# A change to a kernel

A Trainium2 kernel in raw Bass. Each change is traced through the code before it is run; then its result is given, and at the end why.

## The inputs

From the reference program:

~~~python
kernel_name = 'mk_seq_postln_d1_jaxref_r8_8416f4'
_drawn_inputs = setup_inputs
def setup_inputs(seed: int=0):
    np.random.seed(seed)
    _w = jnp.asarray
    def _L0_attn_setup():
        import jax, jax.numpy as jnp
        import numpy as np
        INFTY_APPROX = 1e+30
        ROTARY_BASE = 10000.0
        D_HEAD = 128
        def rope(x, base=ROTARY_BASE):
            *_, length, width = x.shape
            half = width // 2
            positions = jnp.arange(length)[:, None].astype(jnp.float32)
            ang_freqs = jnp.power(base, -jnp.arange(half) / half)[None, :]
            radians = positions * ang_freqs
            cos = jnp.cos(radians).astype(x.dtype)[None, None]
            sin = jnp.sin(radians).astype(x.dtype)[None, None]
            even, odd = jnp.split(x, 2, axis=-1)
            return jnp.concatenate([even * cos - odd * sin, even * sin + odd * cos], axis=-1)
        key = jax.random.key(seed)
        ks = jax.random.split(key, 5)
        B, T, M, H, D = (2, 256, 128, 8, D_HEAD)
        x = jax.random.normal(ks[0], (B, T, M), dtype=jnp.float32)
        scale = M ** (-0.5)
        wq = jax.random.normal(ks[1], (M, H, D), dtype=jnp.float32) * scale
        wk = jax.random.normal(ks[2], (M, H, D), dtype=jnp.float32) * scale
        wv = jax.random.normal(ks[3], (M, H, D), dtype=jnp.float32) * scale
        wo = jax.random.normal(ks[4], (H, D, M), dtype=jnp.float32) * scale
        return {'x': x, 'wq': wq, 'wk': wk, 'wv': wv, 'wo': wo}
    _L0_attn_in = _L0_attn_setup()
    def _L0_ffn_setup():
        import jax, jax.numpy as jnp
        import numpy as np
        EPS = 1e-12
        def rms_norm(t, gamma):
            n = jnp.maximum(jnp.linalg.norm(t, axis=-1, keepdims=True), EPS)
            scale = jnp.sqrt(jnp.asarray(t.shape[-1], t.dtype))
            return t / n * scale * gamma
        key = jax.random.key(seed)
        ks = jax.random.split(key, 4)
        b, s, d = (4, 512, 128)
        e, t = (8, 64)
        hidden = 4 * d
        return {'x': jax.random.normal(ks[0], (b, s, d), dtype=jnp.float32), 'gamma_x': jnp.ones((d,), dtype=jnp.float32), 'gamma_slot': jnp.ones((d,), dtype=jnp.float32), 'slot_embeds': jax.random.normal(ks[1], (e, t, d), dtype=jnp.float32), 'w1': jax.random.normal(ks[2], (d, hidden), dtype=jnp.float32) * (1.0 / np.sqrt(d)), 'w2': jax.random.normal(ks[3], (hidden, d), dtype=jnp.float32) * (1.0 / np.sqrt(hidden))}
    _L0_ffn_in = _L0_ffn_setup()
    _d = {'L0_attn_x': _L0_attn_in['x'], 'L0_attn_wq': _L0_attn_in['wq'], 'L0_attn_wk': _L0_attn_in['wk'], 'L0_attn_wv': _L0_attn_in['wv'], 'L0_attn_wo': _L0_attn_in['wo'], 'L0_ffn_gamma_x': _L0_ffn_in['gamma_x'], 'L0_ffn_gamma_slot': _L0_ffn_in['gamma_slot'], 'L0_ffn_slot_embeds': _L0_ffn_in['slot_embeds'], 'L0_ffn_w1': _L0_ffn_in['w1'], 'L0_ffn_w2': _L0_ffn_in['w2']}
    _x0 = _d['L0_attn_x']
    _d['L0_attn_x'] = jax.random.normal(jax.random.fold_in(jax.random.key(seed), 1), (8, 1024, 128), dtype=_x0.dtype)
    del _x0
    return _d
def setup_inputs(seed=0):
    import zlib
    import numpy as np
    out = dict(_drawn_inputs(seed))
    spreads = {'L0_ffn_gamma_x': (1.0, 0.2), 'L0_ffn_gamma_slot': (1.0, 0.2)}
    factors = {}
    for name, (base, spread) in spreads.items():
        noise = np.random.default_rng([zlib.crc32(name.encode()), seed]).standard_normal(out[name].shape)
        drawn = base * np.exp(spread * noise) if base else spread * noise
        out[name] = jnp.asarray(drawn.astype(out[name].dtype))
    for name, factor in factors.items():
        out[name] = (out[name] * factor).astype(out[name].dtype)
    return out
~~~

## The kernel

This version passes the check below. Parts that the changes do not touch are left out, as marked.

~~~python
from contextlib import ExitStack
import numpy as np
import concourse.bass as bass
from concourse import mybir
P = 128
BANK = 512
ALU = mybir.AluOpType
ACT = mybir.ActivationFunctionType
AX = mybir.AxisListType
F32 = mybir.dt.float32
F32R = mybir.dt.float32r
BF16 = mybir.dt.bfloat16
# ... lines 13 to 16 left out
WQ_HI, WQ_LO, WK_HI, WK_LO = range(4)
# ... lines 18 to 24 left out
    def sem(self, name):
        return self.ctx.enter_context(self.nc.semaphore(name))
def matmul_split(pe, out, stat_hi, stat_lo, mov_hi, mov_lo, start, stop):
    pe.matmul(out, stat_hi, mov_hi, start=start, stop=False, skip_group_check=True)
    pe.matmul(out, stat_hi, mov_lo, start=False, stop=False, skip_group_check=True)
    return pe.matmul(out, stat_lo, mov_hi, start=False, stop=stop, skip_group_check=True)
def f32(ap):
    return ap.bitcast(F32)
class Kept:
    def __init__(self, s, H, T, N, F):
        NT, D = T // P, P
# ... lines 36 to 38 left out
        self.x_t = [s.sb(f"x_t{i}", [P, 2, T], F32R) for i in range(2)]
        self.rope = s.sb("rope", [P, 2, T], F32)
        self.unrot = [s.sb(f"unrot_{n}", [P, T], F32) for n in "qk"]
        self.rot = [s.sb(f"rot_{n}", [P, T], F32) for n in "qk"]
        self.swapped = [s.sb(f"swapped_{n}", [P, T], F32) for n in "qk"]
# ... lines 44 to 85 left out
    half = D // 2
# ... lines 87 to 105 left out
FIRST_HEADS = 2
class Head:
    def __init__(self, loop, at, heads):
        self.loop, self.at, self.heads = loop, at, heads
        self.par, self.no = at % 2, at % 8
    def step(self, by):
        return Head(self.loop, self.at + by, self.heads)
    def number(self):
        return self.loop * 16 + self.at
    def batch(self):
        return self.loop * 2 + self.at // 8
    def live(self, first=0, end=0):
        return not isinstance(self.loop, int) or first <= self.number() < self.heads + end
    def made(self):
        return self.number() + 1
    def turns(self, name):
        return (self.number() + TURN_FILLS[name][1]) * NB_TURN + (TURN_FILLS[name][0] + 1 - TURNS_OF_NO_HEAD)
def attention_block(nc, x, x_cols, wq, wk, wv, wo, rope_c, rope_s, gamma_x, gamma_slot, slots, w1, kept, y_t, inv_rows):
    B, T, M = x.shape
    H = wq.shape[1]
    NT = T // P
    D = P
    heads = B * H
    assert NT == 8 and H == 8 and B % 2 == 0
    with ExitStack() as ctx:
# ... lines 131 to 133 left out
        unrot, rot, swapped, y_head, y_sum, ident = (kept.unrot, kept.rot, kept.swapped, kept.y_head, kept.y_sum,
# ... lines 135 to 137 left out
        pt_split = s.sb("pt_split", [P, 2, 4, BANK], F32R)
# ... lines 139 to 143 left out
        causal = s.sb("causal", [P, T], BF16)
        ps_slot = s.ps("ps_slot", [P, 2, T])
        ps_turn = s.ps("ps_turn", [P, 2, BANK])
# ... lines 147 to 152 stand in the diff
        w_landed = {n: s.sem(f"w_landed_{n}") for n in "qkvo"}
# ... lines 154 to 159 stand in the diff
        maxed = {t: s.sem(f"maxed{t}") for t in TILES}
        exped = {t: s.sem(f"exped{t}") for t in TILES}
        turned, turn_hi, turn_lo = s.sem("turned"), s.sem("turn_hi"), s.sem("turn_lo")
        raw_made = [s.sem(f"raw_made_{n}") for n in "qk"]
        cos_made = [s.sem(f"cos_made_{n}") for n in "qk"]
        swap_landed = [s.sem(f"swap_landed_{n}") for n in "qk"]
        sin_made = [s.sem(f"sin_made_{n}") for n in "qk"]
        rotated = [s.sem(f"rotated_{n}") for n in "qk"]
        hi_made = [s.sem(f"hi_made_{n}") for n in "qk"]
        lo_made = [s.sem(f"lo_made_{n}") for n in "qk"]
        v_hi, v_lo = s.sem("v_hi"), s.sem("v_lo")
# ... lines 171 to 182 left out
        def is_step(head, number):
            return isinstance(head.loop, int) and head.number() == number
        token_slot, se_slot = ps_slot[:, (heads - 1) % 2, :], ps_slot[:, (heads + 1) % 2, 0:BANK]
# ... lines 186 to 196 stand in the diff
            return slot(name, head)[:, at:at + WIDTH[t]]
        def probs_tile(t):
            return probs[:, PROBS_AT[t]:PROBS_AT[t] + WIDTH[t]]
        def turn_bank(name, head):
            return ps_turn[:, TURN_FILLS[name][0] % 2, :]
        def turn_views(name, head, part):
            at = TURN_AT.get(name, 0)
            for t, j0, j1 in TURN_FILLS[name][2:]:
                c = (t % 4) * P
                src = turn_bank(name, head)[:, at:at + (j1 - j0) * P].rearrange("p (j c) -> p j c", c=P)
                buf = pt_low if t < 4 else pt_split if j0 == 0 else pt_high
# ... lines 208 to 221 left out
        def loads_x(head, half=0):
            return head.no == X_STEP + half and head.live() and head.batch() + 1 < B
        def half_cols(half):
            return slice(half * BANK, (half + 1) * BANK)
        def wvo_part(part):
            return kept.wvo[:, part, :, :].rearrange("p h m -> p (h m)")
        both_y = ps_y[:, :, :].rearrange("p g c -> p (g c)")
        both_turn = ps_turn[:, :, :].rearrange("p g c -> p (g c)")
# ... lines 230 to 233 left out
        def _(sp):
            def load_x(batch):
                sp.dma_start(kept.x_raw[:, :], x_cols[batch, :, :]).then_inc(x_landed, 16)
            def swap(which, head):
                if not head.live():
                    return
                sp.wait_ge(raw_made[which], head.made() * (2 - which))
                if head.step(-1).live():
                    sp.wait_ge(rotated[which], head.step(-1).made())
                for half in range(2):
                    sp.dma_start(swapped[which][64 * half:64 * half + 64, :],
                                 unrot[which][64 - 64 * half:128 - 64 * half, :]).then_inc(swap_landed[which], 16)
# ... lines 246 to 265 left out
            def step(head):
                before, after = head.step(-1), head.step(1)
                swap(1, after)
                store_inv(before)
                swap(0, after)
                store_y(head.step(-2))
                if loads_x(head.step(2)):
                    load_x(head.step(2).batch() + 1)
                spread_inv(before)
                if is_step(head, heads - 3):
# ... lines 276 to 284 stand in the diff
                    sp.dma_start(kept.w1_raw, w1).then_inc(small_landed, 16)
                    sp.dma_start(kept.gammas[:, 0:1], gamma_x.rearrange("(p a) -> p a", a=1)).then_inc(small_landed, 16)
                    sp.dma_start(kept.gammas[:, 1:2], gamma_slot.rearrange("(p a) -> p a", a=1)).then_inc(small_landed, 16)
            for half in range(2):
                sp.dma_start(kept.x_raw[:, half_cols(half)], x_cols[0, :, half_cols(half)])\
# ... lines 290 to 298 stand in the diff
            pool.memset(kept.minus_half[:, :], -0.5).then_inc(consts, 1)
            pool.memset(ident[:, :], 0.0).then_inc(consts, 1)
# ... lines 301 to 306 left out
            def mul_cos_k(head):
                if not head.live():
                    return
                if head.step(-1).live():
                    pool.wait_ge(lo_made[1], head.step(-1).made())
                pool.wait_ge(raw_made[1], head.made())
                pool.tensor_tensor(rot[1][:, :], unrot[1][:, :], kept.rope[:, 0, :], ALU.mult).then_inc(cos_made[1], 1)
# ... lines 314 to 320 stand in the diff
                if not head.live():
                    return
                pool.wait_ge(cos_made[which], head.made() * (2 - which))
                pool.wait_ge(sin_made[which], head.made())
                pool.tensor_tensor(rot[which][:, :], rot[which][:, :], swapped[which][:, :],
                                   ALU.add).then_inc(rotated[which], 1)
            def split_lo(which, head):
# ... lines 328 to 331 left out
                pool.tensor_tensor(out[:, 1, :], rot[which][:, :], f32(out[:, 0, :]), ALU.subtract)\
                    .then_inc(lo_made[which], 1)
            def add_y(head):
                if not head.live():
                    return
                if head.no == 0:
# ... lines 338 to 341 left out
                    pool.tensor_scalar(y_sum[:, :], y_head[:, :], 1.0, 1.0, ALU.mult, ALU.mult).then_inc(y_added, 1)
# ... lines 343 to 347 left out
            def step(head):
                before, after = head.step(-1), head.step(1)
                mul_cos_k(after)
                mul_sin(1, after)
                rotate_add(1, after)
                mul_sin(0, after)
                rotate_add(0, after)
                split_lo(1, after)
                split_lo(0, after)
                if is_step(head, heads - 1):
                    norm_ahead()
                if not is_step(head, heads):
                    add_y(before)
            def norm_ahead():
                done = [0]
                def step(ins):
                    done[0] += 1
                    ins.then_inc(norm_step, 1)
                    pool.wait_ge(norm_step, done[0])
# ... lines 367 to 372 left out
                step(pool.tensor_scalar(rms, kept.stats[:, 1, 0:NC, 0], 1e-24, 1.0, ALU.max, ALU.mult))
                step(pool.tensor_tensor(rms, rms, kept.minus_half[:, 0:NC], ALU.pow))
                for c in range(NC):
# ... lines 376 to 386 stand in the diff
            def exp(name, head, i=0):
                if not head.live():
                    return
                t = SLOT_TILES[name][i]
                act.wait_ge(maxed[t], head.made())
                act.activation(probs_tile(t), score_tile(name, head, i), ACT.Exp, scale=-1.0,
                               bias=neg_max[:, head.par, t:t + 1],
                               accum_out=sums[:, head.par, t:t + 1]).then_inc(exped[t], 1)
            def raw_k(head):
                if not head.live():
                    return
                act.wait_ge(filled["k"], head.made())
                if head.step(-1).live():
                    act.wait_ge(sin_made[1], head.step(-1).made())
                act.activation(unrot[1][:, :], slot("k", head), ACT.Copy).then_inc(raw_made[1], 1)
            def raw_q(head):
                if not head.live():
                    return
                if head.step(-1).live():
                    act.wait_ge(sin_made[0], head.step(-1).made())
                act.wait_ge(filled["q"], head.made() * 2)
                for place, half in enumerate((0, 1)):
                    if place == 1:
                        act.wait_ge(cos_made[0], head.made() * 2 - 1)
                    act.activation(unrot[0][:, half_cols(half)], slot("q", head)[:, half_cols(half)],
                                   ACT.Copy).then_inc(raw_made[0], 1)
            def split_hi(which, head):
                if not head.live():
                    return
                act.wait_ge(rotated[which], head.made())
                act.activation(qk[head.par][which][:, 0, :], rot[which][:, :], ACT.Copy).then_inc(hi_made[which], 1)
            def split_v_hi(head):
                if not head.live(-2, -2):
                    return
                _, _, v_pair, tiles = v_of(head)
                act.wait_ge(filled["v"], head.made() + 2)
                act.activation(v_pair[:, 0, tiles, :, :], v_sums(head).rearrange("p (t i d) -> p t i d", t=4, i=2),
                               ACT.Copy).then_inc(v_hi, 1)
# ... lines 425 to 433 left out
            def turn_shared(before, head):
                act.wait_ge(turned, head.turns("4b"))
                if before.live():
                    act.wait_ge(high_done, before.made())
                    for hi, src in turn_views("10", before, 0):
                        last = act.activation(hi, src, ACT.Copy)
                if head.live():
                    for hi, src in turn_views("4b", head, 0):
                        last = act.activation(hi, src, ACT.Copy)
                last.then_inc(turn_hi, 1)
            def split_x_hi(head, half):
                act.wait_ge(x_landed, head.batch() * 16 + 16)
                act.activation(x_half(head, half, 0), kept.x_raw[:, half_cols(half)], ACT.Copy).then_inc(x_hi, 1)
            def split_rest_hi(n, part, scale):
                act.wait_ge(rest_landed, 32)
                act.activation(kept.w[:, FIRST_HEADS:H, part, :],
# ... lines 450 to 457 stand in the diff
                act.wait_ge(first_x_landed[half], 16)
                act.activation(kept.x_t[0][:, 0, half_cols(half)], kept.x_raw[:, half_cols(half)], ACT.Copy)\
                   .then_inc(first_x_hi, 1)
            act.dma_start(w_raw["v"], wv.rearrange("d h m -> d (h m)")).then_inc(w_landed["v"], 16)
# ... lines 462 to 480 stand in the diff
                    split_v_hi(before)
                if not is_step(head, 0):
                    split_hi(0, head)
                turn("4a", before)
                turn("7a", before)
                exp("s32", before, 1)
                exp("s32", before, 0)
                if not is_step(head, 0):
                    raw_k(after)
                    raw_q(after)
# ... lines 491 to 513 stand in the diff
                turn("5b", head)
            steps(act, step, 16)
        @block.vector
        def _(dve):
            def rowmax(name, head, i=0):
# ... lines 519 to 521 left out
                dve.wait_ge(filled[name], head.made())
# ... lines 523 to 531 left out
            def mul_cos_q(head):
                if not head.live():
                    return
                if head.step(-1).live():
                    dve.wait_ge(lo_made[0], head.step(-1).made())
                dve.wait_ge(filled["q"], head.made() * 2 - 1)
                for place, half in enumerate((1, 0)):
                    if place == 1:
                        dve.wait_ge(raw_made[0], head.made() * 2 - 1)
                    dve.tensor_tensor(rot[0][:, half_cols(half)], slot("q", head)[:, half_cols(half)],
                                      kept.rope[:, 0, half_cols(half)], ALU.mult).then_inc(cos_made[0], 1)
# ... lines 543 to 558 left out
            def split_v_lo(head):
                if not head.live(-2, -2):
                    return
                _, _, v_pair, tiles = v_of(head)
                dve.wait_ge(v_hi, head.made() + 2)
                dve.tensor_tensor(v_pair[:, 1, tiles, :, :], v_sums(head).rearrange("p (t i d) -> p t i d", t=4, i=2),
                                  f32(v_pair[:, 0, tiles, :, :]), ALU.subtract).then_inc(v_lo, 1)
            def scale_y(g, head):
# ... lines 567 to 573 left out
                dve.tensor_tensor(y_head[:, g * BANK:(g + 1) * BANK].rearrange("d (p t) -> d p t", t=4),
                                  ps_y[:, g, :].rearrange("d (t p) -> d p t", p=P),
                                  inv_b[:, :].rearrange("d (p t) -> d p t", t=NT)[:, :, tiles],
                                  ALU.mult).then_inc(y_scaled[g], 1)
            def split_x_lo(head, half):
                dve.wait_ge(x_hi, head.batch() * 2 + (half + 1))
                dve.tensor_tensor(x_half(head, half, 1), kept.x_raw[:, half_cols(half)], f32(x_half(head, half, 0)),
                                  ALU.subtract).then_inc(x_lo, 1)
            def split_slots():
                dve.wait_ge(small_landed, 48)
                dve.tensor_tensor(kept.gamma_both[:, :], kept.gammas[:, 0:1], kept.gammas[:, 1:2], ALU.mult).then_inc(se_hi, 1)
                dve.wait_ge(se_turned, 1)
                dve.wait_ge(se_hi, 1)
                dve.tensor_scalar(kept.se_t[:, 0, :], se_slot, kept.gamma_both[:, 0:1], None, ALU.mult).then_inc(se_hi, 1)
                dve.wait_ge(se_hi, 2)
                dve.scalar_tensor_tensor(kept.se_t[:, 1, :], se_slot, kept.gamma_both[:, 0:1], f32(kept.se_t[:, 0, :]),
                                         ALU.mult, ALU.subtract).then_inc(se_lo, 1)
            def split_rest_lo(n, hi, lo, scale):
                raw_w = rest_raw[n][:, 0:(H - FIRST_HEADS) * D].rearrange("p (h d) -> p h d", d=D)
                dve.wait_ge(rest_hi, ("k", "q").index(n) + 1)
                dve.scalar_tensor_tensor(kept.w[:, FIRST_HEADS:H, lo, :], raw_w, scale,
                                         f32(kept.w[:, FIRST_HEADS:H, hi, :]), ALU.mult, ALU.subtract)\
                   .then_inc(w_lo[n], 1)
            def step(head):
                before, after = head.step(-1), head.step(1)
                if not is_step(head, 0):
                    mul_cos_q(after)
                invert(before)
                if is_step(head, heads - 1):
                    dve.wait_ge(ahead_landed, 32)
                    dve.wait_ge(tokens_turned, 1)
                    dve.tensor_tensor(kept.res, token_slot.rearrange("p (t m) -> p t m", m=D), kept.x_row,
# ... lines 606 to 611 stand in the diff
                    for t in range(NT):
                        last = dve.tensor_scalar(kept.z_row_first[:, t, 0:D], kept.res[:, t, :],
                                                 kept.neg_mean[:, 0, t:t + 1], kept.z_scale[:, t:t + 1], ALU.add, ALU.mult)
# ... lines 615 to 628 stand in the diff
                if is_step(head, heads - 1):
                    dve.wait_ge(tokens_added, 1)
                    for t in range(NT):
# ... lines 632 to 636 left out
                    last.then_inc(stats_b, 1)
                rowmax("s5", head)
                if is_step(head, 0):
# ... lines 640 to 645 stand in the diff
                    dve.wait_ge(se_landed, 16)
                    for c in range(NC):
                        dve.tensor_tensor_reduce(kept.se_sq[:, c, :], kept.se_raw[:, c, :], kept.se_raw[:, c, :], 1.0, 0.0,
                                                 ALU.mult, ALU.add, kept.stats[:, 1, c, 0:1]).then_inc(se_squared, 1)
# ... lines 650 to 652 left out
                if is_step(head, heads):
                    dve.wait_ge(z_hi, 1)
                    dve.tensor_tensor(kept.z_t[:, 1, :], z_slot, f32(kept.z_t[:, 0, :]), ALU.subtract).then_inc(z_lo, 1)
                    dve.tensor_copy(kept.w1_s[:, 0, :], kept.w1_raw).then_inc(w1_hi, 1)
                    dve.wait_ge(w1_hi, 1)
                    dve.tensor_tensor(kept.w1_s[:, 1, :], kept.w1_raw, f32(kept.w1_s[:, 0, :]), ALU.subtract)\
                       .then_inc(w1_lo, 1)
                split_v_lo(head)
                rowmax("s32", head, 1)
                rowmax("s32", head, 0)
                turn("4a", head)
# ... lines 664 to 680 stand in the diff
                dve.tensor_tensor(rot[which][:, :], rot[which][:, :], swapped[which][:, :],
                                  ALU.add).then_inc(rotated[which], 1)
            def first_split_lo(which):
                dve.wait_ge(hi_made[which], 1)
                out = qk[0][which]
                dve.tensor_tensor(out[:, 1, :], rot[which][:, :], f32(out[:, 0, :]), ALU.subtract)\
                    .then_inc(lo_made[which], 1)
            split_first_w("k", WK_HI, WK_LO, 1.0)
            split_first_w("q", WQ_HI, WQ_LO, 1.0 / P)
            for half in range(2):
# ... lines 691 to 708 stand in the diff
        def _(pe):
            def project_half(which, head, half):
                w = kept.w[:, head.no, :, :]
                hi, lo = ((WQ_HI, WQ_LO), (WK_HI, WK_LO))[which]
# ... lines 713 to 718 stand in the diff
                    return
                project_half(1, head, 0)
                project_half(1, head, 1).then_inc(filled["k"], 1)
            def project_q(head, half):
                if not head.live():
                    return
                project_half(0, head, half).then_inc(filled["q"], 1)
            def project_v(head):
                if not head.live(-2, -2):
                    return
                first, xt, _, tiles = v_of(head)
                hi, lo = (kept.wvo[:, part, first:first + 2, :].rearrange("p h d -> p (h d)") for part in range(2))
                for i, t in enumerate(range(tiles.start, tiles.stop)):
                    own = slice(t * P, (t + 1) * P)
                    last = matmul_split(pe, v_sums(head)[:, i * 2 * D:(i + 1) * 2 * D], xt[:, 0, own], xt[:, 1, own],
                                        hi, lo, True, True)
                last.then_inc(filled["v"], 1)
            def scores(name, head):
# ... lines 737 to 747 left out
                last.then_inc(filled[name], 1)
# ... lines 749 to 794 left out
            def weigh_split(head):
# ... lines 796 to 798 left out
                weigh(head, ps_y[:, 1, :], pt_split, 0, False, True).then_inc(split_done, 1)
# ... lines 800 to 809 left out
            def step(head):
                before, after = head.step(-1), head.step(1)
# ... lines 812 to 822 left out
                if before.live():
                    pe.wait_ge(lo_made[0], before.made())
# ... lines 825 to 827 left out
                if is_step(head, 1):
                    pe.wait_ge(v_lo, 2)
# ... lines 830 to 852 left out
                if head.live():
                    pe.wait_ge(lo_made[1], head.made())
                    pe.wait_ge(lo_made[0], head.made())
                free_slot(raw_made[1], after)
                if is_step(head, heads - 1):
# ... lines 858 to 870 stand in the diff
                weigh_split(before)
                if is_step(head, heads):
                    pe.wait_ge(z_made, 1)
                    for t in range(NT):
                        last = pe.transpose(z_slot[:, t * P:(t + 1) * P], kept.z_row_first[:, t, 0:D], ident[:, :])
# ... lines 876 to 881 stand in the diff
                turn("6b", head, ("4b", head))
# ... lines 883 to 889 stand in the diff
            for half in range(2):
# ... lines 891 to 914 stand in the diff
def ffn_block(nc, x, kept, y_t, c_rows, r_rows, slots, w1, w2, out):
    B, T, D = x.shape
    N = slots.shape[0] * slots.shape[1]
    F = w1.shape[1]
    NT, NC, FC = T // P, N // P, F // P
    assert D == P and N == BANK and F == BANK and NT == 8 and B % 2 == 0 and B >= 4
    D1 = D + 1
    with ExitStack() as ctx:
        s = Scope(nc, ctx)
        y_in, x_row, res, z_t, se_t, w1_s = kept.y_in, kept.x_row, kept.res, kept.z_t, kept.se_t, kept.w1_s
        x1 = [kept.x1_first, s.sb("x1_other", [P, NT, D], F32)]
# ... lines 926 to 972 left out
        def half_cols(half):
            return slice(half * BANK, (half + 1) * BANK)
        def slot(i):
            return ps_slot[:, i % 2, :]
# ... lines 977 to 992 left out
        def _(sp):
# ... lines 994 to 1008 left out
            def spread_rows(b, par, half, first):
                sp.wait_ge(row_peaked, b * NT + (half + 1) * NT // 2)
                own = r_rows[par:par + 1, half_cols(half)]
# ... lines 1012 to 1016 left out
                sp.dma_start(row_b[:, half, :], own.to_broadcast([P, BANK])).then_inc(row_landed[half], 16)
# ... lines 1018 to 1047 left out
        def _(pool):
            pool.tensor_tensor(kept.y_sum[:, :], kept.y_sum[:, :], kept.y_head[:, :], ALU.add).then_inc(last_y_added, 1)
            pool.memset(z_row[1][:, :, D:D1], 1.0).then_inc(consts, 1)
            pool.memset(proc[:, :, D:D1], 1.0).then_inc(consts, 1)
            pool.memset(out_row[:, :, :], 0.0).then_inc(out_free, 1)
            pool.sem_inc(out_made, 1)
# ... lines 1054 to 1056 left out
                def step(ins):
                    Steps.at += 1
                    ins.then_inc(ln_step, 1)
                    pool.wait_ge(ln_step, base + Steps.at)
# ... lines 1061 to 1064 left out
            def output_rows(b):
                pool.wait_ge(out_free, b * 16 + 1)
                for t in range(NT):
                    pool.tensor_scalar(out_row[:, t, :], res2[:, t, :], neg_mean[:, 1, t:t + 1],
                                       rstd[:, 1, t:t + 1], ALU.add, ALU.mult).then_inc(out_made, 1)
# ... lines 1070 to 1076 left out
            def sub_rows(b, par, half, first, chunks=range(NC)):
# ... lines 1078 to 1081 left out
                for c in chunks:
                    out, src = (rows.rearrange("q (t p) -> q t p", t=4) for rows in
                                (comb[:, c, half_cols(half)], logits[par][:, c, half_cols(half)]))
                    pool.tensor_tensor(out, src, row_b[:, half, :].rearrange("q (p t) -> q t p", t=4),
                                       ALU.subtract).then_inc(subbed, 1)
# ... lines 1087 to 1112 left out
            pool.sem_inc(last_norm_known, 1)
            sub_rows(B - 1, 1, 1, False, range(2, NC))
            for half, (made, rows) in enumerate(((first_rows, (0, 1)), (last_rows, (4, 6)))):
# ... lines 1116 to 1119 left out
                pool.sem_inc(half_normed, 1)
                for t in rows:
                    pool.tensor_scalar(last_out[:, t, :], res[:, t, :], neg_mean[:, 1, t:t + 1],
                                       rstd[:, 1, t:t + 1], ALU.add, ALU.mult).then_inc(made, 1)
        @block.scalar
        def _(act):
# ... lines 1126 to 1137 left out
            def split_zt(half, made, value, src, done):
                act.wait_ge(made, value)
                act.activation(z_t[:, 0, half_cols(half)], src, ACT.Copy).then_inc(done, 1)
            def split_slot_in(b):
                act.wait_ge(slots_turned, b + 1)
                act.activation(slot_in[:, 0, :], turn("slots"), ACT.Copy, scale=gammas[:, 0:1]).then_inc(slot_in_hi, 1)
# ... lines 1144 to 1177 left out
        def _(dve):
# ... lines 1179 to 1197 left out
            def split_zt(half, made, value, src, done):
                dve.wait_ge(made, value)
                dve.tensor_tensor(z_t[:, 1, half_cols(half)], src, f32(z_t[:, 0, half_cols(half)]),
                                  ALU.subtract).then_inc(done, 1)
            def find_peak(b, par, c):
                dve.wait_ge(logits_in, b * NC + (c + 1))
                dve.tensor_reduce(neg_peak[:, par, c:c + 1], slot(c), AX.X, ALU.max, negate=True).then_inc(peaked, 1)
            def turn_peaks(b, par):
                dve.wait_ge(peaked, b * NC + NC)
                dve.tensor_scalar(peak[:, par, :], neg_peak[:, par, :], -1.0, None, ALU.mult).then_inc(peak_made, 1)
# ... lines 1208 to 1305 left out
        def _(pe):
# ... lines 1307 to 1316 left out
            def find_logits(c):
                own = slice(c * P, (c + 1) * P)
# ... lines 1319 to 1343 left out
            def find_hidden(half):
                for i in range(2):
                    own = slice((2 * half + i) * P, (2 * half + i + 1) * P)
# ... lines 1347 to 1349 left out
            def sum_proc(chunks):
                for n in chunks:
                    own = slice(n * P, (n + 1) * P)
# ... lines 1353 to 1453 left out
def build(nc, x, wq, wk, wv, wo, gamma_x, gamma_slot, slots, w1, w2, rope_c, rope_s, x_cols, out):
    B, T, M = x.shape
    H = wq.shape[1]
# ... lines 1457 to 1459 left out
    r_rows = nc.dram_tensor("r_rows", (2, T), F32, kind="Internal").ap()
    with ExitStack() as ctx:
        kept = Kept(Scope(nc, ctx), H, T, slots.shape[0] * slots.shape[1], w1.shape[1])
# ... lines 1463 to 1481 left out
~~~

## The check

Each version is built for the chip and then run in the instruction-level simulator with its race detector on. The run must end, and the outputs must be finite and agree with the reference within bounds. A version can fail by a data race, a semaphore race, a deadlock, NaN or inf, wrong values, a read of memory that it has not written, or a refusal by the build. The simulator fills memory that was never written with NaN and refuses most reads of bytes that still belong to an earlier tile.

## Change 1, to the kernel above

~~~diff
--- before.py
+++ after.py
@@ -147,6 +147,9 @@
         ps_y = s.ps("ps_y", [P, 2, BANK])
         w_raw = {n: probs[:, i * H * P:(i + 1) * H * P] for i, n in enumerate("qkvo")}
         rest_raw = {"k": y_head, "q": y_sum}
+        w_first = {n: w_raw[n][:, D // 2:D // 2 + FIRST_HEADS * D] for n in "kq"}
+        w_crossed = {n: w_raw[n][:, 0:D] for n in "kq"}
+        crossed = [[pt_split[:, part, i, 0:D] for part in range(2)] for i in range(2)]
         consts = s.sem("consts")
         first_x_landed = [s.sem(f"first_x_landed{h}") for h in range(2)]
         rope_landed = [s.sem(f"rope_landed_{n}") for n in ("cos", "sin")]
@@ -154,6 +157,8 @@
         rest_landed, rest_hi = s.sem("rest_landed"), s.sem("rest_hi")
         first_x_hi, first_x_lo = s.sem("first_x_hi"), s.sem("first_x_lo")
         w_hi, w_lo = ({n: s.sem(f"w_{part}_{n}") for n in "qk"} for part in ("hi", "lo"))
+        crossed_landed, crossed_hi, crossed_lo = s.sem("crossed_landed"), s.sem("crossed_hi"), s.sem("crossed_lo")
+        crossed_filled = s.sem("crossed_filled")
         wvo_made, wvo_hi, wvo_lo = s.sem("wvo_made"), s.sem("wvo_hi"), s.sem("wvo_lo")
         x_landed, x_hi, x_lo = s.sem("x_landed"), s.sem("x_hi1"), s.sem("x_lo1")
         filled = {name: s.sem(f"filled_{name}") for name in SLOT_FILLS}
@@ -186,11 +191,13 @@
         z_slot = ps_slot[:, heads % 2, :]
         def slot(name, head):
             place, step = SLOT_FILLS[name]
+            if name in "kq" and head.number() == 1:
+                return both_turn if name == "k" else both_y
             return ps_slot[:, (head.at + step + place) % 2, :]
         def v_sums(head):
             if head.number() >= 0:
                 return slot("v", head)
-            return (both_turn, both_y)[head.number() + 2]
+            return both_y
         def score_tile(name, head, i):
             t = SLOT_TILES[name][i]
             at = i * BANK + SLOT_OFFSET.get(name, 0)
@@ -276,9 +283,9 @@
                     sp.dma_start(kept.y_in, y_t[0, :, :]).then_inc(ahead_landed, 16)
                 if is_step(head, heads - 2):
                     last = head.step(1).made()
-                    sp.wait_ge(swap_landed[0], last * 32)
+                    sp.wait_ge(swap_landed[0], (last - 1) * 32)
                     sp.dma_start(kept.x_row, x[0, :, :].rearrange("(t p) m -> p t m", p=P)).then_inc(ahead_landed, 16)
-                    sp.wait_ge(swap_landed[1], last * 32)
+                    sp.wait_ge(swap_landed[1], (last - 1) * 32)
                     sp.wait_ge(cos_made[1], last)
                     sp.dma_start(kept.se_raw, slots.rearrange("e t d -> (e t) d").rearrange("(c p) d -> p c d", p=P))\
                       .then_inc(se_landed, 16)
@@ -290,9 +297,6 @@
                   .then_inc(first_x_landed[half], 16)
             for i, table in enumerate((rope_c, rope_s)):
                 sp.dma_start(kept.rope[:, i, :], table).then_inc(rope_landed[i], 16)
-            first = Head(0, 0, heads)
-            swap(1, first)
-            swap(0, first)
             steps(sp, step, 16)
         @block.gpsimd
         def _(pool):
@@ -314,7 +318,7 @@
             def mul_sin(which, head):
                 if not head.live():
                     return
-                pool.wait_ge(swap_landed[which], head.made() * 32)
+                pool.wait_ge(swap_landed[which], head.number() * 32)
                 pool.tensor_tensor(swapped[which][:, :], swapped[which][:, :], kept.rope[:, 1, :],
                                    ALU.mult).then_inc(sin_made[which], 1)
             def rotate_add(which, head):
@@ -376,11 +380,12 @@
                     last = pool.tensor_scalar(kept.se_row[:, c, :], kept.se_raw[:, c, :], kept.rms[:, c:c + 1],
                                               float(P) ** 0.5, ALU.mult, ALU.mult)
                 last.then_inc(se_norm, 1)
+            pool.sem_inc(raw_made[0], 2)
             first = Head(0, 0, heads)
             pool.wait_ge(rope_landed[0], 16)
             mul_cos_k(first)
             pool.wait_ge(rope_landed[1], 16)
-            mul_sin(0, first)
+            pool.wait_ge(lo_made[0], 1)
             steps(pool, step, 16)
         @block.scalar
         def _(act):
@@ -450,8 +455,10 @@
                                rest_raw[n][:, 0:(H - FIRST_HEADS) * D].rearrange("p (h d) -> p h d", d=D),
                                ACT.Copy, scale=scale).then_inc(rest_hi, 1)
             for n, w in (("k", wk), ("q", wq)):
-                act.dma_start(w_raw[n][:, 0:FIRST_HEADS * D], w[:, 0:FIRST_HEADS, :].rearrange("m h d -> m (h d)"))\
+                act.dma_start(w_first[n], w[:, 0:FIRST_HEADS, :].rearrange("m h d -> m (h d)"))\
                    .then_inc(w_landed[n], 16)
+            for n, w in (("k", wk), ("q", wq)):
+                act.dma_start(w_raw[n][:, 0:D // 2], w[:, 0, D // 2:D]).then_inc(crossed_landed, 16)
             act.wait_ge(consts, 1)
             act.activation(inv[:, 0, :], kept.minus_half[:, :], ACT.Exp)
             for half in range(2):
@@ -462,19 +469,21 @@
             act.dma_start(w_raw["o"].rearrange("p (h m) -> p h m", h=H), wo.rearrange("h d m -> d h m"))\
                .then_inc(w_landed["o"], 16)
             first, second = Head(0, 0, heads), Head(0, 1, heads)
-            raw_k(first)
-            raw_q(first)
             for n, w in (("k", wk), ("q", wq)):
                 act.dma_start(rest_raw[n][:, 0:(H - FIRST_HEADS) * D], w[:, FIRST_HEADS:H, :].rearrange("m h d -> m (h d)"))\
                    .then_inc(rest_landed, 16)
+            act.wait_ge(crossed_landed, 32)
+            for which, n, scale in ((1, "k", 1.0), (0, "q", 1.0 / P)):
+                act.wait_ge(w_landed[n], 16)
+                act.activation(crossed[which][0], w_crossed[n], ACT.Copy, scale=scale).then_inc(crossed_hi, 1)
+            raw_k(first)
+            split_rest_hi("k", WK_HI, 1.0)
+            split_rest_hi("q", WQ_HI, 1.0 / P)
+            raw_k(second)
+            split_hi(1, first)
+            split_hi(0, first)
             act.wait_ge(wvo_made, 1)
-            act.activation(wvo_part(0), both_y, ACT.Copy).then_inc(wvo_hi, 1)
-            split_hi(1, first)
-            raw_k(second)
-            split_v_hi(first.step(-2))
-            split_hi(0, first)
-            raw_q(second)
-            split_v_hi(first.step(-1))
+            act.activation(wvo_part(0), slot("k", first), ACT.Copy).then_inc(wvo_hi, 1)
             def step(head):
                 before, after = head.step(-1), head.step(1)
                 if before.live():
@@ -491,23 +500,27 @@
                 turn("2", before, low_done)
                 turn("5a", before)
                 exp("s4", head)
+                if is_step(head, 0):
+                    raw_q(after)
+                    exp("s7", head)
+                    split_v_hi(head.step(-2))
                 turn("3", before)
                 turn_shared(before, head)
                 if is_step(head, heads):
                     act.wait_ge(z_turned, 1)
                     act.activation(kept.z_t[:, 0, :], z_slot, ACT.Copy).then_inc(z_hi, 1)
-                exp("s7", head)
+                if not is_step(head, 0):
+                    exp("s7", head)
                 for half in range(2):
                     if loads_x(head, half):
                         split_x_hi(head, half)
                 exp("s6", head)
-                if is_step(head, 0):
-                    split_rest_hi("k", WK_HI, 1.0)
-                    split_rest_hi("q", WQ_HI, 1.0 / P)
                 split_hi(1, after)
                 turn("7b", head)
                 turn("6b", head)
                 exp("s5", head)
+                if is_step(head, 0):
+                    split_v_hi(before)
                 exp("s10", head, 1)
                 exp("s10", head, 0)
                 turn("6a", head, split_done)
@@ -606,6 +619,8 @@
                                       ALU.add).then_inc(tokens_added, 1)
                 turn("2", before)
                 rowmax("s4", head)
+                if is_step(head, 0):
+                    mul_cos_q(after)
                 turn("5a", before)
                 if is_step(head, heads):
                     dve.wait_ge(normed, 1)
@@ -615,14 +630,13 @@
                     last.then_inc(z_made, 1)
                 rowmax("s7", head)
                 if is_step(head, 0):
-                    split_v_lo(before)
+                    split_rest_lo("k", WK_HI, WK_LO, 1.0)
+                    split_v_lo(head.step(-2))
                 turn("3", before)
                 turn_shared(before, head)
                 if is_step(head, heads):
                     split_slots()
                 rowmax("s6", head)
-                if is_step(head, 0):
-                    split_rest_lo("k", WK_HI, WK_LO, 1.0)
                 for half in range(2):
                     if loads_x(head, half):
                         split_x_lo(head, half)
@@ -640,6 +654,8 @@
                     split_rest_lo("q", WQ_HI, WQ_LO, 1.0 / P)
                 turn("7b", head)
                 turn("6b", head)
+                if is_step(head, 0):
+                    split_v_lo(before)
                 rowmax("s10", head, 0)
                 rowmax("s10", head, 1)
                 if is_step(head, heads - 1):
@@ -664,17 +680,30 @@
                 scale_y(0, before)
                 turn("7a", head)
             def split_first_w(n, hi, lo, scale):
-                raw_w = w_raw[n].rearrange("p (h d) -> p h d", h=H)[:, 0:FIRST_HEADS, :]
+                raw_w = w_first[n].rearrange("p (h d) -> p h d", d=D)
                 dve.wait_ge(w_landed[n], 16)
                 dve.tensor_scalar(kept.w[:, 0:FIRST_HEADS, hi, :], raw_w, scale, None, ALU.mult).then_inc(w_hi[n], 1)
                 dve.wait_ge(w_hi[n], 1)
                 dve.scalar_tensor_tensor(kept.w[:, 0:FIRST_HEADS, lo, :], raw_w, scale,
                                          f32(kept.w[:, 0:FIRST_HEADS, hi, :]), ALU.mult, ALU.subtract)\
                    .then_inc(w_lo[n], 1)
+            def split_crossed_lo(place, which, n, scale):
+                dve.wait_ge(crossed_hi, place + 1)
+                dve.scalar_tensor_tensor(crossed[which][1], w_crossed[n], scale, f32(crossed[which][0]),
+                                         ALU.mult, ALU.subtract).then_inc(crossed_lo, 1)
             def first_sin_k():
                 dve.wait_ge(rope_landed[1], 16)
-                dve.wait_ge(swap_landed[1], 32)
-                dve.tensor_tensor(swapped[1][:, :], swapped[1][:, :], kept.rope[:, 1, :], ALU.mult).then_inc(sin_made[1], 1)
+                dve.wait_ge(crossed_filled, 1)
+                dve.tensor_tensor(swapped[1][:, :], both_turn, kept.rope[:, 1, :], ALU.mult).then_inc(sin_made[1], 1)
+            def first_cos_sin_q():
+                for place, half in enumerate((1, 0)):
+                    cols = half_cols(half)
+                    dve.wait_ge(filled["q"], place + 1)
+                    dve.tensor_tensor(rot[0][:, cols], slot("q", first)[:, cols], kept.rope[:, 0, cols],
+                                      ALU.mult).then_inc(cos_made[0], 1)
+                    dve.wait_ge(crossed_filled, place + 2)
+                    last = dve.tensor_tensor(swapped[0][:, cols], both_y[:, cols], kept.rope[:, 1, cols], ALU.mult)
+                last.then_inc(sin_made[0], 1)
             def first_add(which):
                 dve.wait_ge(sin_made[which], 1)
                 dve.wait_ge(cos_made[which], 2 - which)
@@ -691,18 +720,18 @@
                 dve.wait_ge(first_x_hi, half + 1)
                 dve.tensor_tensor(kept.x_t[0][:, 1, half_cols(half)], kept.x_raw[:, half_cols(half)],
                                   f32(kept.x_t[0][:, 0, half_cols(half)]), ALU.subtract).then_inc(first_x_lo, 1)
-            first, second = Head(0, 0, heads), Head(0, 1, heads)
+            first = Head(0, 0, heads)
+            split_crossed_lo(0, 1, "k", 1.0)
+            split_crossed_lo(1, 0, "q", 1.0 / P)
+            first_sin_k()
             dve.wait_ge(rope_landed[0], 16)
-            mul_cos_q(first)
-            first_sin_k()
+            first_cos_sin_q()
             first_add(1)
+            first_add(0)
+            first_split_lo(1)
+            first_split_lo(0)
             dve.wait_ge(wvo_hi, 1)
-            dve.tensor_tensor(wvo_part(1), both_y, f32(wvo_part(0)), ALU.subtract).then_inc(wvo_lo, 1)
-            first_split_lo(1)
-            first_add(0)
-            first_split_lo(0)
-            mul_cos_q(second)
-            split_v_lo(first.step(-2))
+            dve.tensor_tensor(wvo_part(1), slot("k", first), f32(wvo_part(0)), ALU.subtract).then_inc(wvo_lo, 1)
             dve.wait_ge(consts, 5)
             steps(dve, step, 16)
         @block.tensor
@@ -713,6 +742,10 @@
                 xt = kept.x_t[head.at // 8 % 2]
                 cols = half_cols(half)
                 return matmul_split(pe, slot("qk"[which], head)[:, cols], w[:, hi, :], w[:, lo, :],
+                                    xt[:, 0, cols], xt[:, 1, cols], True, True)
+            def project_crossed(which, half, out):
+                xt, cols = kept.x_t[0], half_cols(half)
+                return matmul_split(pe, out[:, cols], crossed[which][0], crossed[which][1],
                                     xt[:, 0, cols], xt[:, 1, cols], True, True)
             def project_k(head):
                 if not head.live():
@@ -858,13 +891,17 @@
                     pe.wait_ge(tokens_added, 1)
                 scores("s4", head)
                 weigh_high(before, (2, 3))
-                if after.live():
+                if is_step(head, 0):
+                    pe.wait_ge(wvo_lo, 1)
+                elif after.live():
                     pe.wait_ge(raw_made[0], after.made() * 2)
                     pe.wait_ge(cos_made[0], after.made() * 2)
                 scores("s7", head)
+                if is_step(head, 0):
+                    pe.wait_ge(raw_made[0], after.made() * 2)
+                    pe.wait_ge(cos_made[0], after.made() * 2)
+                    project_v(head.step(-2))
                 turn("3", before, ("2", before))
-                if is_step(head, 0):
-                    pe.wait_ge(v_lo, 1)
                 turn_shared(before, head)
                 free_slot(exped[4], head)
                 scores("s6", head)
@@ -876,6 +913,9 @@
                     last.then_inc(z_turned, 1)
                 free_slot(exped[7], head)
                 scores("s5", head)
+                if is_step(head, 0):
+                    pe.wait_ge(v_lo, 1)
+                    project_v(before)
                 free_slot(exped[6], head)
                 scores("s10", head)
                 turn("7b", head, ("3", before))
@@ -883,7 +923,7 @@
                 weigh_low(before)
                 turn("6a", head, ("7b", head))
             pe.wait_ge(consts, 4)
-            for i in range(40):
+            for i in range(28):
                 pe.transpose(both_turn[:, i % 8 * P:(i % 8 + 1) * P], ident[:, :], ident[:, :])
             first, second = Head(0, 0, heads), Head(0, 1, heads)
             pe.wait_ge(w_lo["k"], 1)
@@ -891,24 +931,27 @@
                 pe.wait_ge(first_x_lo, half + 1)
                 last = project_half(1, first, half)
             last.then_inc(filled["k"], 1)
+            pe.wait_ge(crossed_lo, 1)
+            for half in range(2):
+                last = project_crossed(1, half, both_turn)
+            last.then_inc(crossed_filled, 1)
             pe.wait_ge(w_lo["q"], 1)
-            project_q(first, 1)
-            project_q(first, 0)
+            pe.wait_ge(crossed_lo, 2)
+            for half in (1, 0):
+                project_q(first, half)
+                project_crossed(0, half, both_y).then_inc(crossed_filled, 1)
+            pe.wait_ge(sin_made[1], 1)
+            project_k(second)
             pe.wait_ge(w_landed["v"], 16)
             pe.wait_ge(w_landed["o"], 16)
+            pe.wait_ge(raw_made[1], 1)
             for h in range(H):
                 own = slice(h * P, (h + 1) * P)
-                last = pe.matmul(both_y[:, own], w_raw["v"][:, own], w_raw["o"][:, own], start=True, stop=True)
+                last = pe.matmul(slot("k", first)[:, own], w_raw["v"][:, own], w_raw["o"][:, own], start=True, stop=True)
             last.then_inc(wvo_made, 1)
-            pe.wait_ge(cos_made[0], 2)
-            pe.wait_ge(raw_made[0], 2)
-            project_k(second)
-            pe.wait_ge(raw_made[1], 1)
+            pe.wait_ge(sin_made[0], 1)
             project_q(second, 1)
             project_q(second, 0)
-            pe.wait_ge(wvo_lo, 1)
-            project_v(first.step(-2))
-            project_v(first.step(-1))
             pe.wait_ge(consts, 5)
             steps(pe, step, 16)
 FFN_TURN = {"proc": 0, "z0": 1, "z1": 0, "slots": 1}
~~~

### Trace

1. Hunks in order.
   - Names: `w_first`, `w_crossed` are views of `w_raw` (in `probs`); `crossed` is four 128-column views of `pt_split`. New semaphores are `crossed_landed/hi/lo/filled`.
   - `slot`: k and q of head 1 move to `both_turn` and `both_y`; `v_sums` of heads -2 and -1 both use `both_y`.
   - SP: `swap_landed` limits drop by 32; the swaps of head 0 go.
   - Pool: `mul_sin` waits `number()*32`; `sem_inc(raw_made[0], 2)`; `mul_sin(0, first)` becomes a wait on `lo_made[0]`.
   - ACT: crossed-weight DMAs and copies; `raw_q(first)` goes; `raw_k(second)` moves ahead of `split_hi(1, first)`; V splits and `raw_q(second)` move into step 0.
   - DVE: crossed low parts, `first_sin_k` from PSUM, `first_cos_sin_q`; `mul_cos_q(second)`, V and rest splits move.
   - PE: crossed projections, 28 warm-ups, the WV·WO product into `slot("k", first)`, V projections into step 0.

2. Crossed weights. The new DMA puts `w[:, 0, 64:128]` in columns 0:64. `w_first` begins at column 64, so columns 64:128 hold head 0's d 0:64. Thus `w_crossed` is d 64..127 followed by d 0..63, the order which `swap` gave. `split_first_w` views the 256 columns of `w_first` as 2 heads of 128, so the shapes agree. Who writes before the reads? ACT waits `crossed_landed` 32 (two DMAs, the full total) and `w_landed[n]` 16. DVE reads after `crossed_hi` 1 for k and 2 for q, both from ACT in order. The bytes are written.

3. `crossed` in `pt_split`. PE reads follow `crossed_lo` 1 and 2. Could a later turn overwrite them early? Turned copies follow PE transposes that come after these matmuls, and the Trainium skill's TensorE page has matmuls complete in program order. No overlap there.

4. First q in PSUM. PE writes half 1 of `slot("q", first)`, then half 1 of `both_y`, then the 0 halves; `filled["q"]` runs 1, 2 and `crossed_filled` runs 2, 3. DVE waits `place + 1` and `place + 2`, so 1, 2 then 2, 3. Each half is 512 fp32, one bank, so while DVE reads half 1, PE writes half 0 elsewhere. `tensor_tensor` takes one PSUM input and one SBUF input, which is legal. Counts match.

5. `swap_landed`. Head 1's swap posts two 16s, so 32, and `mul_sin` waits 1*32. A middle head, 10, waits 320 after ten swaps. The last head, `heads - 1`, waits `(heads - 1)*32`, and the SP wait of `(last - 1)*32` with `last = heads` is equal. The count is right.

6. `raw_made[0]`. Pool adds 2 in place of `raw_q(first)`. Head 1's DVE wait is 3, PE and SP waits are 4. Can ACT's increments alone reach 3? They are two and depend on the wait, so no. Is Pool's increment ordered before ACT's? Pool then runs `mul_cos_k(first)`, whose `cos_made[1]` feeds `first_add(1)`, then `rotated[1]`, then ACT's `split_hi(1, first)`, which precedes `raw_q(second)` in step 0. The chain orders it.

7. `unrot[1]` under the moved `raw_k(second)`. Its writer and readers for head 0 are:
   - ACT `raw_k(first)` writes `unrot[1]`, `raw_made[1]` = 1.
   - Pool `mul_cos_k(first)` waits `rope_landed[0]` 16 and `raw_made[1]` 1, reads `unrot[1]`, and signals `cos_made[1]`.
   - The swap DMA no longer reads it for head 0.
   
   ACT `raw_k(second)` overwrites the whole of `unrot[1]` after `filled["k"]` 2 and `sin_made[1]` 1. Do those imply that Pool has finished reading?

8. Follow `sin_made[1]`. For head 0 it comes from DVE `first_sin_k`, which waits `rope_landed[1]` and `crossed_filled` 1 and multiplies `both_turn`. DVE's wait for `cos_made[1]` is in `first_add(1)`, which follows `first_sin_k` and `first_cos_sin_q`. So `sin_made[1]` = 1 carries nothing about Pool's product. From head 1 on, Pool issues `mul_cos_k` and then `mul_sin`, which signals `sin_made[1]`, with `rotate_add` carrying `cos_made`; head 0 is the exception.

9. Follow `filled["k"]` 2. PE `project_k(second)` is preceded by waits on `consts` 4, `w_lo`, `first_x_lo`, `crossed_lo` and `sin_made[1]` 1. None is signalled by `mul_cos_k(first)`. On ACT the instructions between the two `raw_k` calls are `split_rest_hi("k")` and `split_rest_hi("q")`, which wait `rest_landed` 32, a DMA count of ACT's own loads. Pool's `consts` increments come from instructions before its `mul_cos_k`.

10. What covered this before? The old ACT order was `split_hi(1, first)`, then `raw_k(second)`. `split_hi` waits `rotated[1]` 1, which follows `first_add(1)` and its wait on `cos_made[1]` 1. The new order puts `raw_k(second)` first, so that cover is gone. `cos_made[1]` reaches ACT only at the later `split_hi(1, first)`. The ACT write of `unrot[1]` and Pool's read of it are unordered: a write-after-read hazard over all 1024 columns.

11. Could it be a harmless pair by address? Both name `unrot[1][:, :]`, the full tile, so it overlaps. If ACT wins, head 0's cosine product takes head 1's k; whether it wins depends on Pool's pace and on when `rope_landed[0]` arrives, but no line forbids it.

12. `slot("k", first)` as the product's target. PE waits `raw_made[1]` 1, so ACT has finished reading k. ACT reads it after `wvo_made`, DVE after `wvo_hi`, and PE waits `wvo_lo` before `scores("s7")`. The slot places of s4 and its neighbours are in left-out lines and stay open.

13. `both_y` and `both_turn` reuse. `project_k(second)` overwrites `both_turn` after `sin_made[1]` 1, which is DVE's read. `project_q(second)` waits `sin_made[0]` 1, signalled by DVE's last `both_y` read. `project_v(head.step(-2))` waits `raw_made[0]` 4 and `cos_made[0]` 4; the next V projection waits `v_lo` 1. Those handovers are sound.

14. Deadlock in the prologue. ACT's `raw_k(second)` needs PE's `project_k(second)`, which needs DVE's `sin_made[1]`, which needs the crossed k matmuls only. ACT's later `wvo_made` wait needs `raw_made[1]` 1, already given. DVE's `wvo_hi` wait follows both `first_split_lo` calls, fed by ACT's `split_hi`. In step 0, `raw_q` and `mul_cos_q` alternate halves: ACT needs `cos_made[0]` 3 and DVE needs `raw_made[0]` 3, each supplied by the other's first half. No cycle shows.

15. Weighing. The arithmetic, counts and PSUM handovers that can be seen hold. The fault met first is in the prologue: ACT's `raw_k(second)` overwrites `unrot[1]` with no wait that covers Pool's `mul_cos_k(first)`. It is a missing order on every schedule, and wrong values would follow only on some. A detector that works from semaphore order should report a data race between ACT and Pool on `unrot[1]`.

Verdict before the run: it fails with a data race (chance of passing: 8 in 100).

### Result

The version failed with a data race.

~~~text
RaceCondition: Single-core race (core 0)
WRITE(unrot_k) without proper synchronization with prior op READ(unrot_k) which is Pool instruction #11, but this WRITE is only synchronized with Pool instructions through #9.
Prior Instruction I-987 :  PL TensorTensor wait:S[raw_made_k]>=1 out=[dt.float32@rot_k_set:[[1024, 128], [1, 1024]]] in=[dt.float32@unrot_k_set:[[1024, 128], [1, 1024]], dt.float32@rope_set:[[2048, 128], [1, 1024]]] op=AluOpType.mult  update:S[cos_made_k]++1
Current Instruction I-2368 : ACT Activation wait:S[sin_made_k]>=1 out=[dt.float32@unrot_k_set:[[1024, 128], [1, 1024]]] in=[dt.float32@ps_turn_set:[[1024, 128], [1, 1024]], 0, 1, 0] func=ActivationFunctionType.Copy  update:S[raw_made_k]++1
~~~

## Trying a fix

Steps 7 to 10 found this fault: the READ(unrot_k), I-987, is Pool's `mul_cos_k(first)`, instruction #11. The WRITE, I-2368, is ACT's moved `raw_k(second)`, synchronized with Pool only through #9. It must wait for `cos_made[1]` 1; later heads get this order through Pool's `sin_made[1]`.

~~~diff
--- before.py
+++ after.py
@@ -480,4 +480,5 @@
             split_rest_hi("k", WK_HI, 1.0)
             split_rest_hi("q", WQ_HI, 1.0 / P)
+            act.wait_ge(cos_made[1], 1)
             raw_k(second)
             split_hi(1, first)
~~~

Pool signals `cos_made[1]` 1 when its read of `unrot[1]` is complete, so ACT's overwrite now follows it. Pool needs only the cosine table and `raw_made[1]` 1, already issued by ACT, so no cycle arises. Pool's next increment needs `raw_made[1]` 2 and follows the new wait. The visible count and buffer handovers hold. The main risk is a hidden fault in step 0, where slot placement and several waits stand in left-out lines. Chance of passing: 77 in 100.

The patched version passed the check.

The run confirms that the race is gone and that no second fault shows in the simulator; the patched version was not run on a chip. The patch cures the fault. It gives up only the overlap of `raw_k(second)` with Pool's product, which was the fault itself, and keeps every moved line. The forecast's open risk in step 0's left-out lines did not show.

## Why change 1 failed

The deciding rule is the Trainium skill's architecture page: engines run in parallel and synchronize only through semaphores, and unsynced access to the same memory is a real hazard. Before the change, `split_hi(1, first)` ahead of `raw_k(second)` supplied the order. A chip could give head 0's cosine product head 1's k if ACT arrives first; no chip run shows it.

The trace in hindsight. Steps 7 to 10 decided it: they follow both of ACT's waits back past Pool's product and name the lost cover of `split_hi(1, first)`.

Step 14 is false in one phrase: `sin_made[1]` "needs the crossed k matmuls only". `first_sin_k` also waits for `rope_landed[1]` 16, and on DVE it follows both `split_crossed_lo` calls, so it needs `crossed_hi` 2 as well. No cycle follows from that.

Step 6 is right that ACT's increments alone cannot reach 3, but its phrase that they "depend on the wait" is false. `raw_q(second)` issues its first copy before it waits for `cos_made[0]` 3, and DVE's `mul_cos_q` signals that 3 before its own wait for `raw_made[0]` 3. The count decides it: without Pool's two, ACT's two for head 1 reach only 2.

Step 12 left the slot places of s4 open because those lines are left out. The patched version passes, which settles that doubt, the counts of steps 4 to 6 and the handovers of step 13 for the simulator only.

To carry over. When a prologue moves a buffer's overwrite ahead of another instruction on its engine, check whether that instruction's wait was what covered an earlier reader on another engine. When a semaphore's first increment comes from a different engine than the later ones, recheck what it proves for that first trip.
